# A change to a kernel

A Trainium2 kernel in raw Bass for eight cores. Each change is traced through the code before it is run; then its result is given, and at the end why.

## The inputs

From the reference program:

~~~python
kernel_name = 'mk_macaron_d1_jaxref_1024_bb3f45'
def setup_inputs(seed: int = 0):
    np.random.seed(seed)
    _w = jnp.asarray
    def _L0_attn_setup():
        import jax, jax.numpy as jnp
        import numpy as np
        B, S, E, H = (4, 4096, 1024, 16)
        D = E // H
        def _xavier(key, out_f, in_f):
            lim = float(np.sqrt(6.0 / (in_f + out_f)))
            return jax.random.uniform(key, (out_f, in_f), jnp.float32, -lim, lim)
        def _feature_map(t):
            return jax.nn.elu(t) + 1.0
        key = jax.random.key(seed)
        ks = jax.random.split(key, 9)
        x = jax.random.normal(ks[0], (B, S, E), jnp.float32)
        Wq = _xavier(ks[1], E, E)
        Wk = _xavier(ks[2], E, E)
        Wv = _xavier(ks[3], E, E)
        Wo = _xavier(ks[4], E, E)
        bq = jnp.zeros((E,), jnp.float32)
        bk = jnp.zeros((E,), jnp.float32)
        bv = jnp.zeros((E,), jnp.float32)
        bo = jnp.zeros((E,), jnp.float32)
        return {'x': x, 'Wq': Wq, 'bq': bq, 'Wk': Wk, 'bk': bk, 'Wv': Wv, 'bv': bv, 'Wo': Wo, 'bo': bo}
    _L0_attn_in = _L0_attn_setup()
    def _L0_ffn_setup():
        import jax, jax.numpy as jnp
        import numpy as np
        DIM = 1024
        MOE_HID = 512
        SHARED_HID = 2048
        N_EXPERTS = 16
        TOP_K = 2
        NORM_TOPK_PROB = True
        key = jax.random.key(seed)
        ks = jax.random.split(key, 9)
        s = 0.02
        x = jax.random.normal(ks[0], (2, 1024, DIM), dtype=jnp.float32)
        Wg = jax.random.normal(ks[1], (N_EXPERTS, DIM), dtype=jnp.float32) * s
        We_gate = jax.random.normal(ks[2], (N_EXPERTS, MOE_HID, DIM), dtype=jnp.float32) * s
        We_up = jax.random.normal(ks[3], (N_EXPERTS, MOE_HID, DIM), dtype=jnp.float32) * s
        We_down = jax.random.normal(ks[4], (N_EXPERTS, DIM, MOE_HID), dtype=jnp.float32) * s
        Ws_gate = jax.random.normal(ks[5], (SHARED_HID, DIM), dtype=jnp.float32) * s
        Ws_up = jax.random.normal(ks[6], (SHARED_HID, DIM), dtype=jnp.float32) * s
        Ws_down = jax.random.normal(ks[7], (DIM, SHARED_HID), dtype=jnp.float32) * s
        Wsg = jax.random.normal(ks[8], (1, DIM), dtype=jnp.float32) * s
        return {'x': x, 'Wg': Wg, 'We_gate': We_gate, 'We_up': We_up, 'We_down': We_down, 'Ws_gate': Ws_gate, 'Ws_up': Ws_up, 'Ws_down': Ws_down, 'Wsg': Wsg}
    _L0_ffn_in = _L0_ffn_setup()
    _d = {
        "L0_attn_x": _L0_attn_in["x"],
        "L0_attn_Wq": _L0_attn_in["Wq"],
        "L0_attn_bq": _L0_attn_in["bq"],
        "L0_attn_Wk": _L0_attn_in["Wk"],
        "L0_attn_bk": _L0_attn_in["bk"],
        "L0_attn_Wv": _L0_attn_in["Wv"],
        "L0_attn_bv": _L0_attn_in["bv"],
        "L0_attn_Wo": _L0_attn_in["Wo"],
        "L0_attn_bo": _L0_attn_in["bo"],
        "L0_ffn_Wg": _L0_ffn_in["Wg"],
        "L0_ffn_We_gate": _L0_ffn_in["We_gate"],
        "L0_ffn_We_up": _L0_ffn_in["We_up"],
        "L0_ffn_We_down": _L0_ffn_in["We_down"],
        "L0_ffn_Ws_gate": _L0_ffn_in["Ws_gate"],
        "L0_ffn_Ws_up": _L0_ffn_in["Ws_up"],
        "L0_ffn_Ws_down": _L0_ffn_in["Ws_down"],
        "L0_ffn_Wsg": _L0_ffn_in["Wsg"],
    }
    _x0 = _d["L0_attn_x"]
    _d["L0_attn_x"] = jax.random.normal(jax.random.fold_in(jax.random.key(seed), 1), (8, 2048, 1024), dtype=_x0.dtype)
    del _x0
    return _d
~~~

## The kernel

This version passes the check below. Parts that the changes do not touch are left out, as marked.

~~~python
import numpy as np
from contextlib import ExitStack
import concourse.bass as bass
import concourse.mybir as mybir
from concourse.bass_utils import run_bass_kernel_spmd
F32 = mybir.dt.float32
BF16 = mybir.dt.bfloat16
I32 = mybir.dt.int32
AF = mybir.ActivationFunctionType
ALU = mybir.AluOpType
AX = mybir.AxisListType
D = 1024
T = 2048
KC = D // 128
NCH = T // 128
HID = 512
NEXP = 16
LN_EPS = 1e-5
Z_EPS = 1e-6
BIG = 3.0e38
LANES = 3
STEPS = 16
LSTEPS = (16, 16, 15)
NSLOT = 47
NBLK = 48
NYS = (24, 23)
NROW = NSLOT * 128
SKIP = 65536.0
SUNIT = [(s % 4, s // 4) if s < 16 else (s // 4, s % 4) for s in range(64)]
S_ROUTE = (11, 3)
S_PRE = (24, 13)
S_SLOT = ([2] * 3 + [1] * 34 + [0] * 10, [2] * 14 + [1] * 23 + [0] * 10)
R_LG, R_M, R_BE, R_ROW, NRT = 1, 16, 49, 52, 74
def s_first(f, p):
    return S_PRE[f] + sum(S_SLOT[f][:p])
def blk(p):
    step = p // LANES
    return (step, NSLOT - 1 - step, 16 + step)[p % LANES]
def build():
    nc = bass.Bass("TRN2", target_bir_lowering=False)
    x_in = nc.dram_tensor("x_in", [T, D], F32, kind="ExternalInput")
    Wq_d = nc.dram_tensor("Wq_d", [128, KC * D], F32, kind="ExternalInput")
    Wk_d = nc.dram_tensor("Wk_d", [128, KC * D], F32, kind="ExternalInput")
    Wv_d = nc.dram_tensor("Wv_d", [128, KC * D], F32, kind="ExternalInput")
    Wo_d = nc.dram_tensor("Wo_d", [128, KC * D], F32, kind="ExternalInput")
    bq_d = nc.dram_tensor("bq_d", [128, KC], F32, kind="ExternalInput")
    bk_d = nc.dram_tensor("bk_d", [1, D], F32, kind="ExternalInput")
    bv_d = nc.dram_tensor("bv_d", [1, D], F32, kind="ExternalInput")
    bo_d = nc.dram_tensor("bo_d", [1, D], F32, kind="ExternalInput")
    wg_d = nc.dram_tensor("wg_d", [128, KC * 17], F32, kind="ExternalInput")
    WgA = nc.dram_tensor("WgA", [NEXP * 128, 4096], F32, kind="ExternalInput")
    WuA = nc.dram_tensor("WuA", [NEXP * 128, 4096], F32, kind="ExternalInput")
    WdA = nc.dram_tensor("WdA", [NEXP * 128, 4096], F32, kind="ExternalInput")
    Ss_d = nc.dram_tensor("Ss_d", [16, 128, 2048], F32, kind="ExternalInput")
    Wsd_d = nc.dram_tensor("Wsd_d", [128, 16 * D], F32, kind="ExternalInput")
    out = nc.dram_tensor("out", [T, D], F32, kind="ExternalOutput")
    xn_d = nc.dram_tensor("xn_d", [T, D], BF16)
    y_d = nc.dram_tensor("y_d", [NROW, D], F32)
    x1_d = nc.dram_tensor("x1_d", [T, D], F32)
    x2_d = nc.dram_tensor("x2_d", [T, D], F32)
    R1 = 16512
    R2 = R1 + 65536
    W3 = R2 + 32768
    SS = W3 + 73728
    WK = SS + 16384
    def at(name, off, shape, dtype=F32):
        return nc.alloc_sbuf_tensor_at(name, shape, dtype, offset=off)
# ... lines 68 to 72 left out
    wo = at("wo", R2, [128, KC, D], BF16)
# ... lines 74 to 82 left out
    bob = at("bob", W3 + 45056, [128, D])
    xin = [at(f"xin{i}", W3 + 49152 + 4096 * i, [128, D]) for i in range(3)]
    yg = [at(f"yg{i}", W3 + 61440 + 4096 * i, [128, D]) for i in range(3)]
    yg6 = [at(f"yg6_{i}", W3 + 4096 * i, [128, D]) for i in range(6)]
    Qf = [at(f"Qf{i}", W3 + 8192 * i, [128, KC, 512], BF16) for i in range(2)]
    x1r = [at(f"x1r{i}", off, [128, D]) for i, off in
           enumerate((W3 + 32768, W3 + 36864, W3 + 40960, W3 + 69632, WK + 12288, WK))]
    Mw = at("Mw", W3 + 49152, [128, KC, D], BF16)
    KVTbd = at("KVTbd", W3 + 65536, [128, KC, 128], BF16)
    esel = at("esel", W3 + 67584, [16, KC * 128], BF16)
    ss = [at(f"ss{i}", SS + 4096 * i, [128, 2048], BF16) for i in range(4)]
    wk = at("wk", SS, [128, KC, D], BF16)
    ysb = [at(f"ysb{i}", WK + 4096 * i, [128, D]) for i in range(2)]
    hT = at("hT", WK + 8192, [128, 512], BF16)
    ht = at("ht", WK + 9216, [128, 512], BF16)
    sg = at("sg", WK + 10240, [128, 512], BF16)
    xgT = at("xgT", WK + 11264, [128, KC, 128], BF16)
    xg = [at(f"xg{i}", WK + 13312 + 2048 * i, [128, D], BF16) for i in range(3)]
    ssg = at("ssg", WK + 19456, [128, 512], BF16)
# ... lines 102 to 118 left out
    same = at("same", WK + 11488, [128, 48])
# ... lines 120 to 144 left out
    rbf = at("rbf", WK + 18432, [16, 512], BF16)
    ksmat = at("ksmat", WK + 19456, [128, KC, 16], BF16)
    CO = WK + 21504
# ... lines 148 to 171 left out
    with ExitStack() as ctx:
        pb = [ctx.enter_context(nc.psum_tensor(f"pb{i}", [128, 512], F32)) for i in range(8)]
        xtb = pb[2][:, :].bitcast(BF16)
        htb = pb[3][:, :].bitcast(BF16)
        def sem(name):
            return ctx.enter_context(nc.semaphore(name))
        def sems(name, n):
            return [sem(f"{name}{i}") for i in range(n)]
        d_wg, d_bq, d_bo = sem("d_wg"), sem("d_bq"), sem("d_bo")
        d_xn = sem("d_xn")
        d_ss, d_gt, d_up, d_dn = sems("d_ss", 4), sems("d_gt", 3), sems("d_up", 3), sems("d_dn", 3)
        d_wsd, d_wk, d_wv, d_wq, d_wo = sem("d_wsd"), sem("d_wk"), sem("d_wv"), sem("d_wq"), sem("d_wo")
        d_yg, d_yh, d_xin = sems("d_yg", 3), sems("d_yh", 6), sems("d_xin", 6)
        d_xr = [sems("d_xra", 3), sems("d_xrb", 6)]
        d_xst, d_x1r, d_x2s, d_out = sems("d_xst", 3), sems("d_x1r", 6), sems("d_x2s", 6), sems("d_out", 6)
        d_xg, d_ys = sems("d_xg", 3), sems("d_ys", 2)
        s_c, s_nbq, s_es, s_z0 = sem("s_c"), sem("s_nbq"), sem("s_es"), sem("s_z0")
        s_bn, s_mv, s_ve, s_rs = sem("s_bn"), sem("s_mv"), sem("s_ve"), sem("s_rs")
        s_nx, s_xt, s_xe = sem("s_nx"), sem("s_xt"), sem("s_xe")
        s_lg, s_rt, s_rk = sem("s_lg"), sem("s_rt"), sem("s_rk")
        s_xz = sem("s_xz")
        s_ir, s_bh, s_tk = sem("s_ir"), sem("s_bh"), sem("s_tk")
        s_bx, s_bxe, s_g, s_u, s_sl = sem("s_bx"), sem("s_bxe"), sem("s_g"), sem("s_u"), sem("s_sl")
        s_h, s_ht, s_hte, s_d = sem("s_h"), sem("s_ht"), sem("s_hte"), sem("s_d")
        s_y0, s_y1 = sem("s_y0"), sem("s_y1")
        s_sg, s_su, s_ssl, s_hs, s_sd = sem("s_sg"), sem("s_su"), sem("s_ssl"), sem("s_hs"), sem("s_sd")
        s_ex, s_scr, s_xa, s_xb, s_x1 = sem("s_ex"), sem("s_scr"), sem("s_xa"), sem("s_xb"), sem("s_x1")
        s_k, s_kt, s_kr, s_kn, s_ke, s_kf = sem("s_k"), sem("s_kt"), sem("s_kr"), sem("s_kn"), sem("s_ke"), sem("s_kf")
        s_v, s_vv, s_kv, s_ka, s_khl = sem("s_v"), sem("s_vv"), sem("s_kv"), sem("s_ka"), sem("s_khl")
        s_ks, s_ksm, s_kvt, s_m, s_ma, s_md = sem("s_ks"), sem("s_ksm"), sem("s_kvt"), sem("s_m"), sem("s_ma"), sem("s_md")
        s_q, s_qr, s_qn, s_qe, s_qf = sem("s_q"), sem("s_qr"), sem("s_qn"), sem("s_qe"), sem("s_qf")
        s_den, s_da, s_rbf, s_r, s_qz = sem("s_den"), sem("s_da"), sem("s_rbf"), sem("s_r"), sem("s_qz")
        s_o, s_xo, s_x2 = sem("s_o"), sem("s_xo"), sem("s_x2")
        block = ctx.enter_context(nc.Block())
        def wait(e, s, v):
            if v > 0:
                e.wait_ge(s, v)
        def half(ap, n):
            return ap[:, n * 512:(n + 1) * 512]
        def ch(c):
            return slice(c * 128, (c + 1) * 128)
        def over_e(tile, ncol, n):
            return bass.AP(tile, 0, [[tile.shape[1], 128], [1, ncol], [0, n]])
        def over_c(tile, n, ncol):
            return bass.AP(tile, 0, [[tile.shape[1], 128], [0, n], [1, ncol]])
        def v3(tile, a, b):
            return bass.AP(tile, 0, [[tile.shape[1], 128], [b, a], [1, b]])
        LNF = (0, 2)
        def sd_bank(f, c):
            return (6, 0, 4)[min(c, 2) if f == 0 else c % 3]
        def landed(f, l, step):
            if l < 2:
                return 16 * (f * 17 + step + 2)
            return 16 * (f * LSTEPS[l] + step + 1)
        @block.tensor
        def _(e):
            def xt(n, c):
                i = n * 16 + c
                src = xn1[c % 2] if n == 1 else xn_tok[:, c, :]
                e.wait_ge(s_nx, i + 1)
                wait(e, s_xe, i)
                if n == 0 and c == 0:
                    e.wait_ge(s_c, 9)
                if n == 1 and c == 0:
                    e.wait_ge(s_bxe, NSLOT)
                for kc in range(KC):
                    m = e.transpose(xtb[:, ch(kc)], src[:, ch(kc)], identb[:, :])
                m.then_inc(s_xt, 1)
            def lg(f, c):
                e.wait_ge(s_xe, LNF[f] * 16 + c + 1)
                if c == 0 and f == 0:
                    e.wait_ge(d_wg, 16)
                if c == 0 and f == 1:
                    e.wait_ge(s_kvt, 2)
                for kc in range(KC):
                    m = e.matmul(pb[3][:, c * 17:c * 17 + 17], xnT[:, kc, ch(c)], wg[:, kc, :],
                                 start=(kc == 0), stop=(kc == KC - 1))
                m.then_inc(s_lg, 1)
            def rank(f):
                e.wait_ge(s_rt, f * NRT + R_M)
                if f == 1:
                    e.wait_ge(s_x2, 32)
                e.matmul(pb[4][:, 0:272], trib[:, :], rM[:, :], start=True, stop=False)
                for c in range(NCH):
                    m = e.matmul(bass.AP(pb[4], (c + 1) * 16, [[512, 128], [16, 16 - c], [1, 16]]), onesb[:, :],
                                 bass.AP(rM, c * 16, [[272, 128], [0, 16 - c], [1, 16]]),
                                 start=False, stop=(c == NCH - 1))
                m.then_inc(s_rk, 1)
            def row_list(f):
                e.wait_ge(s_rt, f * NRT + R_ROW)
                e.wait_ge(s_bh, f + 1)
                for i in range(32):
                    m = e.matmul(pb[5][:, 0:96], rowA[:, i, :], blkB[:, i, :], start=(i == 0), stop=(i == 31))
                m.then_inc(s_tk, 1)
# ... lines 266 to 282 left out
            def bxt(f, p):
                g = f * NSLOT + p
                e.wait_ge(d_xg[p % 3], 16 * (f * LSTEPS[p % 3] + p // 3 + 1))
                wait(e, s_bxe, g)
                if p == 0:
                    e.wait_ge(s_xe, LNF[f] * 16 + 16)
                for kc in range(KC):
                    m = e.transpose(xtb[:, ch(kc)], xg[p % 3][:, ch(kc)], identb[:, :])
                m.then_inc(s_bx, 1)
# ... lines 292 to 325 left out
            def hid_t(f, p):
                g = f * NSLOT + p
                e.wait_ge(s_h, g + 1)
                wait(e, s_hte, g)
                if p == 0:
                    e.wait_ge(s_rt, f * NRT + R_LG)
                for hc in range(4):
                    m = e.transpose(htb[:, ch(hc)], ht[:, ch(hc)], identb[:, :])
                m.then_inc(s_ht, 1)
# ... lines 335 to 352 left out
            def sh_down(f, c):
# ... lines 354 to 363 left out
                else:
                    e.wait_ge(s_x1, 2 * c if f == 0 else 32 + 2 * (c - 2))
                for n in range(2):
                    for hc in range(16):
# ... lines 368 to 371 left out
            def keys(c):
                e.wait_ge(s_xe, 16 + c + 1)
                if c == 0:
                    e.wait_ge(d_wk, 16)
                    e.wait_ge(s_x1, 4)
                for n in range(2):
                    wait(e, s_kt, 2 * (c - 1) + n + 1)
                    for kc in range(KC):
                        m = e.matmul(pb[n][:, :], xnTa[:, kc, ch(c)], half(wk[:, kc, :], n),
                                     start=(kc == 0), stop=(kc == KC - 1))
                    m.then_inc(s_k, 1)
            def values(c):
                if c == 0:
                    e.wait_ge(d_wv, 16)
                    e.wait_ge(s_x1, 2)
                for n in range(2):
                    wait(e, s_vv, 2 * (c - 1) + n + 1)
                    for kc in range(KC):
                        m = e.matmul(pb[6 + n][:, :], xnTa[:, kc, ch(c)], half(wv[:, kc, :], n),
                                     start=(kc == 0), stop=(kc == KC - 1))
                    m.then_inc(s_v, 1)
            def kv(c):
                e.wait_ge(s_kf, 2 * c + 2)
                e.wait_ge(s_vv, 2 * c + 2)
                if c == 0:
                    e.wait_ge(s_hte, NSLOT)
                for h in range(16):
                    p0, col = 64 * (h % 2), 64 * (h // 2)
                    m = e.matmul(pb[3][p0:p0 + 64, col:col + 64], Vsb[c % 2][:, h * 64:(h + 1) * 64],
                                 Ksb[c % 2][:, h * 64:(h + 1) * 64],
                                 start=(c == 0 and h < 2), stop=(c == NCH - 1 and h >= 14))
                m.then_inc(s_kv, 1)
            def keys_values():
                sh_down(0, 1)
                sh_down(0, 2)
                xt(1, 0)
                for c in range(NCH):
                    keys(c)
                    values(c)
                    if c + 1 < NCH:
                        xt(1, c + 1)
                    if c + 3 < NCH:
                        sh_down(0, c + 3)
                    kv(c)
            def query(t, qc):
# ... lines 417 to 422 left out
                if qc == 0:
                    e.wait_ge(s_xe, 16 + 4 * t + 4)
                for kc in range(KC):
                    m = e.matmul(pb[q % 2][:, :], wq[:, kc, ch(qc)], xnTa[:, kc, t * 512:(t + 1) * 512],
                                 start=(kc == 0), stop=(kc == KC - 1))
                m.then_inc(s_q, 1)
            def ksum():
                e.wait_ge(s_khl, 2)
                e.wait_ge(s_vv, 32)
                for kc in range(KC):
                    e.matmul(pb[6][:, kc:kc + 1], kshi[:, ch(kc)], onesb[:, 0:1], start=True, stop=False)
                    m = e.matmul(pb[6][:, kc:kc + 1], kslo[:, ch(kc)], onesb[:, 0:1], start=False, stop=True)
                m.then_inc(s_ks, 1)
            def kv_out():
                e.wait_ge(s_kvt, 2)
                e.wait_ge(d_wo, 16)
                e.wait_ge(s_x1, 32)
                for kc in range(KC):
                    for n in range(2):
                        wait(e, s_ma if n == 0 else s_md, kc)
                        e.matmul(pb[4 + n][:, :], KVTbd[:, kc, :], half(wo[:, kc, :], n),
                                 start=True, stop=True).then_inc(s_m, 1)
            def denom(t):
                e.wait_ge(s_qf, 8 * t + 8)
                e.wait_ge(s_ksm, 2)
                wait(e, s_qz, 8 * t)
                for kc in range(KC):
                    m = e.matmul(pb[6][0:16, :], ksmat[:, kc, :], Qf[t % 2][:, kc, :],
                                 start=(kc == 0), stop=(kc == KC - 1))
                m.then_inc(s_den, 1)
            def recip_rows(t, k):
                r = 8 * t + k
                e.wait_ge(s_rbf, t + 1)
                wait(e, s_qz, r - 1)
                if r == 0:
                    e.wait_ge(s_es, 1)
                    e.wait_ge(s_vv, 32)
                if k == 1:
                    e.wait_ge(s_da, t + 1)
                e.matmul(pb[7 - k % 2][:, :], esel[:, ch(k)], rbf[:, :], start=True, stop=True).then_inc(s_r, 1)
            def out_proj(t, cc, n):
                c = 4 * t + cc
                if cc == 0 and n == 0:
                    e.wait_ge(s_qz, 8 * t + 8)
                if c == 0:
                    e.wait_ge(s_ma, 8)
                    e.wait_ge(s_md, 8)
                else:
                    e.wait_ge(s_x2, 2 * (c - 1) + n + 1)
                for kc in range(KC):
                    m = e.matmul(pb[4 + n][:, :], Qf[t % 2][:, kc, ch(cc)], half(Mw[:, kc, :], n),
                                 start=(kc == 0), stop=(kc == KC - 1))
                m.then_inc(s_o, 1)
            def out_quarter(t):
                for cc in range(4):
                    for n in range(2):
                        out_proj(t, cc, n)
                        if (cc, n) == (2, 0):
                            xt(2, 4 * t)
                        if (cc, n) == (3, 0):
                            lg(1, 4 * t)
                            xt(2, 4 * t + 1)
                        if t == 2 and 2 * cc + n >= 2:
                            recip_rows(3, 2 * cc + n - 2)
                lg(1, 4 * t + 1)
                if t < 2:
                    denom(t + 1)
                else:
                    recip_rows(3, 6)
                    recip_rows(3, 7)
            def query_quarter(t):
                for qc in range(KC):
                    query(t, qc)
                    if qc >= 2:
                        recip_rows(t - 1, qc - 2)
                    if t >= 2:
                        if qc == 0:
                            xt(2, 4 * t - 6)
                        if qc == 2:
                            lg(1, 4 * t - 6)
                            xt(2, 4 * t - 5)
                        if qc == 4:
                            lg(1, 4 * t - 5)
                recip_rows(t - 1, 6)
                recip_rows(t - 1, 7)
                if t == 3:
                    denom(3)
# ... lines 510 to 563 left out
        def _(e):
            def evac(n, c):
                i = n * 16 + c
                e.wait_ge(s_xt, i + 1)
                dst = xnTa if n == 1 else xnT
                if n == 1:
                    e.wait_ge(s_sd, 2 * (c + 1))
                if n == 2 and c == 0:
                    e.wait_ge(s_m, 16)
                e.activation(dst[:, :, ch(c)], xtb.rearrange("p (k q) -> p k q", q=128), AF.Copy).then_inc(s_xe, 1)
            def s_silu(f, s):
                u = f * 64 + s
                e.wait_ge(s_sg, u + 1)
                wait(e, s_hs, u)
                e.activation(ssg[:, :], pb[6][:, :], AF.Silu).then_inc(s_ssl, 1)
            def blocks(f):
# ... lines 580 to 582 left out
                for p in range(-1, NSLOT + 1):
# ... lines 584 to 590 left out
                    if p + 1 < NSLOT:
                        e.wait_ge(s_bx, g + 2)
                        wait(e, s_u, g + 1)
                        e.activation(xgT[:, :, :], xtb.rearrange("p (k q) -> p k q", q=128),
                                     AF.Copy).then_inc(s_bxe, 1)
                    if p >= 1:
                        e.wait_ge(s_d, 2 * (g - 1) + 1)
                        wait(e, d_ys[(p - 1) % 2], 16 * (f * NYS[(p - 1) % 2] + (p - 1) // 2))
                        e.activation(half(ysb[(p - 1) % 2], 0), pb[4][:, :], AF.Copy).then_inc(s_y0, 1)
                wait(e, s_scr, 8 * f)
                e.activation(ex[:, 0:16], dl[:, :], AF.Exp).then_inc(s_ex, 1)
                e.activation(ex[:, 16:32], l16[:, :], AF.Exp, scale=-1.0).then_inc(s_ex, 1)
            def key_map(c):
                for n in range(2):
                    i = 2 * c + n
                    e.wait_ge(s_kt, i + 1)
                    wait(e, s_kf, i - 1)
                    e.activation(kr[n][:, :], kt[n][:, :], AF.Relu).then_inc(s_kr, 1)
                    e.wait_ge(s_kr, i + 1)
                    e.activation(kt[n][:, :], kt[n][:, :], AF.Relu, scale=-1.0).then_inc(s_kn, 1)
                    e.wait_ge(s_kn, i + 1)
                    e.activation(ke[n][:, :], kt[n][:, :], AF.Exp, scale=-1.0).then_inc(s_ke, 1)
            def query_map(t, qc):
                q = t * 8 + qc
                if q == 0:
                    e.wait_ge(s_kf, 32)
                    e.wait_ge(s_ke, 32)
                    e.wait_ge(s_nbq, 1)
                e.wait_ge(s_q, q + 1)
                wait(e, s_qf, q - 1)
                e.activation(kr[q % 2][:, :], pb[q % 2][:, :], AF.Relu, bias=bq[:, qc:qc + 1]).then_inc(s_qr, 1)
                wait(e, s_qe, q - 1)
                e.activation(kt[q % 2][:, :], pb[q % 2][:, :], AF.Relu, bias=nbq[:, qc:qc + 1],
                             scale=-1.0).then_inc(s_qn, 1)
                e.wait_ge(s_qn, q + 1)
                e.activation(ke[q % 2][:, :], kt[q % 2][:, :], AF.Exp, scale=-1.0).then_inc(s_qe, 1)
# ... lines 627 to 631 left out
            blocks(0)
            for c in range(NCH):
                evac(1, c)
                key_map(c)
            for qc in range(KC):
                query_map(0, qc)
            e.wait_ge(s_x1, 32)
            for kc in range(KC):
                e.wait_ge(s_m, 2 * kc + 1)
                e.activation(Mw[:, kc, 0:512], pb[4][:, :], AF.Copy).then_inc(s_ma, 1)
            for t in range(1, 4):
                for qc in range(KC):
                    query_map(t, qc)
                    if t >= 2 and qc == 0:
                        evac(2, 4 * t - 6)
                    if t >= 2 and qc == 2:
                        evac(2, 4 * t - 5)
                evac(2, 4 * t - 4)
                evac(2, 4 * t - 3)
# ... lines 651 to 663 left out
        def _(e):
            def stats(n, c, src):
# ... lines 666 to 672 left out
                if n < 2:
                    e.bn_stats(st[c % 2][:, 0, :], half(src, 0)).then_inc(s_bn, 1)
                e.bn_stats(st[c % 2][:, 1, :], half(src, 1)).then_inc(s_bn, 1)
                e.wait_ge(s_bn, 2 * i + 2)
                e.bn_aggr(mv[:, c, :], st[c % 2][:, :, :]).then_inc(s_mv, 1)
            def norm(n, c, src):
# ... lines 679 to 691 left out
                e.tensor_scalar(dst, src[:, :], mv[:, c, 0:1], rs[:, c:c + 1],
                                op0=ALU.subtract, op1=ALU.mult).then_inc(s_nx, 1)
            def s_mul(f, s):
                u = f * 64 + s
                j, t = SUNIT[s]
                if u == 64:
                    e.wait_ge(s_q, 32)
                if s == 32:
                    e.wait_ge(d_xn, 256 * (f + 1))
                e.wait_ge(s_su, u + 1)
                e.wait_ge(s_ssl, u + 1)
                e.tensor_mul(hsh[:, j, t * 512:(t + 1) * 512], ssg[:, :], pb[7][:, :]).then_inc(s_hs, 1)
            def route(f):
                b = f * NRT
                e.wait_ge(s_lg, f * 16 + 16)
                if f == 1:
                    e.wait_ge(s_qe, 32)
                    e.wait_ge(s_qf, 32)
                    e.wait_ge(s_r, 32)
                    e.wait_ge(s_den, 4)
                    e.wait_ge(s_ks, 1)
# ... lines 713 to 729 left out
                e.wait_ge(s_rt, b + 1)
                e.tensor_copy(l16[:, :], bass.AP(rL, 16, [[272, 128], [17, 16]])).then_inc(s_rt, 1)
                e.tensor_reduce(m1[:, :], L3, axis=AX.X, op=ALU.max).then_inc(s_rt, 1)
                e.wait_ge(s_rt, b + 3)
# ... lines 734 to 919 left out
            def combine_routed(f, c):
                n = (3, 6)[f]
                x, rows, landed_y = (xin, xin6)[f][c % n], (yg, yg6)[f], (d_yg, d_yh)[f]
                e.wait_ge(d_xr[f][c % n], 16 * (c // n + 1))
                e.wait_ge(landed_y[2 * c % n], 16 * (2 * c // n + 1))
                e.scalar_tensor_tensor(x[:, :], rows[2 * c % n][:, :], sc[:, c:c + 1], x[:, :],
                                       op0=ALU.mult, op1=ALU.add).then_inc(s_xa, 1)
                e.wait_ge(s_xa, f * 16 + c + 1)
                e.wait_ge(landed_y[(2 * c + 1) % n], 16 * ((2 * c + 1) // n + 1))
                e.scalar_tensor_tensor(x[:, :], rows[(2 * c + 1) % n][:, :], s2c[:, c:c + 1], x[:, :],
                                       op0=ALU.mult, op1=ALU.add).then_inc(s_xb, 1)
            def combine_shared(f, c):
                bank = sd_bank(f, c)
                x = xin[c % 3] if f == 0 else xin6[c % 6]
                e.wait_ge(s_xb, f * 16 + c + 1)
                for n in range(2):
                    e.wait_ge(s_sd, f * 32 + 2 * c + n + 1)
                    e.scalar_tensor_tensor(half(x, n), pb[bank + n][:, :], sc[:, 16 + c:17 + c],
                                           half(x, n), op0=ALU.mult, op1=ALU.add).then_inc(s_x1, 1)
            def key_bias(c, n):
                i = 2 * c + n
                e.wait_ge(s_k, i + 1)
                wait(e, s_ke, i - 1)
                if i == 0:
                    e.wait_ge(d_bo, 48)
                e.tensor_tensor(kt[n][:, :], pb[n][:, :], half(bkb, n), op=ALU.add).then_inc(s_kt, 1)
            def value_bias(c, n):
                i = 2 * c + n
                e.wait_ge(s_v, i + 1)
                wait(e, s_kv, c - 1)
                e.tensor_tensor(half(Vsb[c % 2], n), pb[6 + n][:, :], half(bvb, n), op=ALU.add).then_inc(s_vv, 1)
            def key_sum(c, n):
                i = 2 * c + n
                e.wait_ge(s_ke, i + 1)
                wait(e, s_kv, c - 1)
                wait(e, s_ka, c - 1)
                e.tensor_tensor(half(Ksb[c % 2], n), kr[n][:, :], ke[n][:, :], op=ALU.add).then_inc(s_kf, 1)
            def keys_values():
                combine_routed(0, 0)
# ... lines 959 to 980 left out
            def query_sum(t, qc):
                q = t * 8 + qc
                e.wait_ge(s_qe, q + 1)
                if t >= 2 and qc == 0:
                    e.wait_ge(s_o, 8 * (t - 1))
                if q == 0:
                    e.wait_ge(s_v, 32)
                e.tensor_tensor(Qf[t % 2][:, qc, :], kr[q % 2][:, :], ke[q % 2][:, :],
                                op=ALU.add).then_inc(s_qf, 1)
            def recip(t):
                e.wait_ge(s_den, t + 1)
                wait(e, s_rbf, t)
                if t == 0:
                    e.wait_ge(s_kv, 16)
                e.tensor_scalar(dsb[:, :], pb[6][0:16, :], Z_EPS, None, op0=ALU.add).then_inc(s_da, 1)
                e.wait_ge(s_da, t + 1)
                wait(e, s_r, 8 * t)
                with nc.allow_low_precision(reason="a cast of the float32 reciprocal, which the broadcast takes as bf16"):
                    e.reciprocal(rbf[:, :], dsb[:, :]).then_inc(s_rbf, 1)
            def q_scale(t, k):
                e.wait_ge(s_r, 8 * t + k + 1)
                e.wait_ge(s_qf, 8 * t + k + 1)
                if k == 0:
                    e.wait_ge(s_den, t + 1)
                e.tensor_tensor(Qf[t % 2][:, k, :], Qf[t % 2][:, k, :], pb[7 - k % 2][:, :],
                                op=ALU.mult).then_inc(s_qz, 1)
            def resid(c, n):
                e.wait_ge(s_o, 2 * c + n + 1)
                e.wait_ge(s_xo, c + 1)
                e.tensor_tensor(half(x1r[c % 6], n), pb[4 + n][:, :], half(x1r[c % 6], n),
                                op=ALU.add).then_inc(s_x2, 1)
                e.wait_ge(s_x2, 2 * c + n + 1)
                if n == 0:
                    if c == 0:
                        e.wait_ge(s_nx, 32)
                        e.wait_ge(s_ve, 32)
                    e.wait_ge(s_mv, 32 + c - 1)
                    e.bn_stats(st[c % 2][:, 0, :], half(x1r[c % 6], 0)).then_inc(s_bn, 1)
                else:
                    stats(2, c, x1r[c % 6])
            def out_quarter(t):
                for cc in range(4):
                    c = 4 * t + cc
                    resid(c, 0)
                    if cc:
                        norm(2, c - 1, x1r[(c - 1) % 6])
                    if t == 2 and cc >= 1:
                        q_scale(3, 2 * cc - 2)
                    resid(c, 1)
                    if t == 2 and cc >= 1:
                        q_scale(3, 2 * cc - 1)
                norm(2, 4 * t + 3, x1r[(4 * t + 3) % 6])
            def query_quarter(t):
                for qc in range(KC):
                    query_sum(t, qc)
                    if qc >= 2:
                        q_scale(t - 1, qc - 2)
                q_scale(t - 1, 6)
                q_scale(t - 1, 7)
                if t == 3:
                    recip(3)
# ... lines 1042 to 1055 left out
            keys_values()
            e.wait_ge(s_z0, 2)
            e.wait_ge(s_kv, 16)
            for i in range(2):
                e.tensor_copy(KVTbd[64 * i:64 * i + 64, :, 64 * i:64 * i + 64],
                              pb[3][64 * i:64 * i + 64, :].rearrange("p (k q) -> p k q", q=64)).then_inc(s_kvt, 1)
            for qc in range(KC):
                query_sum(0, qc)
            e.wait_ge(s_ks, 1)
            e.wait_ge(s_z0, 3)
            for i in range(2):
                e.tensor_copy(bass.AP(ksmat, 64 * i * 128 + i, [[128, 64], [18, KC]]),
                              pb[6][64 * i:64 * i + 64, 0:KC]).then_inc(s_ksm, 1)
            for kc in range(KC):
                e.wait_ge(s_m, 2 * kc + 2)
                e.tensor_copy(Mw[:, kc, 512:1024], pb[5][:, :]).then_inc(s_md, 1)
            recip(0)
            for t in range(1, 4):
                query_quarter(t)
                out_quarter(t - 1)
                if t < 3:
                    recip(t)
                if t == 3:
                    q_scale(3, 6)
                    q_scale(3, 7)
# ... lines 1081 to 1096 left out
        def _(e):
            last_row = e.to_reg(NEXP * 128 - 1)
            last_tok = e.to_reg(T - 1)
            def rstd(n, c):
                i = n * 16 + c
                e.wait_ge(s_mv, i + 1)
                if n and c == 0:
                    e.wait_ge(s_nx, n * 16)
                e.tensor_scalar(ve[:, c:c + 1], mv[:, c, 1:2], LN_EPS, None, op0=ALU.add).then_inc(s_ve, 1)
                e.wait_ge(s_ve, i + 1)
                e.tensor_tensor(rs[:, c:c + 1], ve[:, c:c + 1], mhalf[:, :], op=ALU.pow).then_inc(s_rs, 1)
            def load_ss(f, j):
                if f == 0 and j >= 4:
                    s = 12 + j - 4 if j < 8 else 4 * (j - 4) + 3
                    e.wait_ge(s_su, s + 1)
                if f == 1 and j < 4:
                    e.wait_ge(s_k, 32)
                if f == 1 and j >= 4:
                    s = 12 + j - 4 if j < 8 else 4 * (j - 4) + 3
                    e.wait_ge(s_su, 64 + s + 1)
                e.dma_start(ss[j % 4][:, :], Ss_d[j, :, :]).then_inc(d_ss[j % 4], 16)
            def fetch(dst, table, b, s):
                e.indirect_dma_start(out=dst[:, :], out_offset=None, in_=table[:, :],
                                     in_offset=bass.IndirectOffsetOnAxis(ap=idx[:, b:b + 1], axis=0),
                                     bounds_check=last_row, oob_is_err=False).then_inc(s, 16)
            def load_gate(f, p):
                l = p % LANES
                if p >= LANES:
                    e.wait_ge(s_g, f * NSLOT + p - LANES + 1)
                fetch(wgt[l], WgA, blk(p), d_gt[l])
            def load_up(f, p):
                l = p % LANES
                if p >= LANES:
                    e.wait_ge(s_u, f * NSLOT + p - LANES + 1)
                fetch(wup[l], WuA, blk(p), d_up[l])
            def load_down(f, p):
                l = p % LANES
                if p >= LANES:
                    e.wait_ge(s_d, 2 * (f * NSLOT + p - LANES + 1))
                fetch(wdn[l], WdA, blk(p), d_dn[l])
            def rows_in(f, p):
                if p == 0:
                    e.wait_ge(s_xz, f + 1)
                if p >= LANES:
                    e.wait_ge(s_bx, f * NSLOT + p - LANES + 1)
                b = blk(p)
                e.indirect_dma_start(out=xg[p % 3][:, :], out_offset=None, in_=xn_d[:, :],
                                     in_offset=bass.IndirectOffsetOnAxis(ap=tok[:, b:b + 1], axis=0),
                                     bounds_check=last_tok, oob_is_err=False).then_inc(d_xg[p % 3], 16)
            def first_experts(part):
                if part == 0:
                    e.dma_start(wgt[0][:, :], WgA[0:128, :]).then_inc(d_gt[0], 16)
                    e.dma_start(wup[0][:, :], WuA[0:128, :]).then_inc(d_up[0], 16)
                if part == 1:
                    e.dma_start(wdn[0][:, :], WdA[0:128, :]).then_inc(d_dn[0], 16)
                    e.dma_start(wgt[1][:, :], WgA[1920:2048, :]).then_inc(d_gt[1], 16)
                if part == 2:
                    e.dma_start(wup[1][:, :], WuA[1920:2048, :]).then_inc(d_up[1], 16)
                    e.dma_start(wdn[1][:, :], WdA[1920:2048, :]).then_inc(d_dn[1], 16)
            def ss_after(f, lo, hi):
                for s in range(lo, hi):
                    j, t = SUNIT[s]
                    if t == 3 and j + 4 < 16:
                        load_ss(f, j + 4)
            def dispatch(f):
                if f == 1:
                    e.wait_ge(s_m, 16)
                    e.wait_ge(s_r, 32)
                    e.wait_ge(s_o, 32)
                    e.wait_ge(d_x2s[4], 32)
                else:
# ... lines 1168 to 1198 left out
            def load_wsd(i):
                q = slice(i * 4096, i * 4096 + 4096)
                e.dma_start(wsd[:, q], Wsd_d[:, q]).then_inc(d_wsd, 16)
# ... lines 1202 to 1221 left out
            def gather(f, q):
# ... lines 1223 to 1229 left out
                if q >= n:
                    e.wait_ge(s_xa if (q - n) % 2 == 0 else s_xb, f * 16 + (q - n) // 2 + 1)
                i = k * 16 + c
                e.indirect_dma_start(out=rows[:, :], out_offset=None, in_=y_d[:, :],
# ... lines 1234 to 1245 left out
            e.iota(iotaD[:, :], pattern=[[-1, 16]], base=16, channel_multiplier=0,
                   allow_small_or_imprecise_dtypes=True).then_inc(s_c, 1)
            e.iota(iotaJ[:, :], pattern=[[128, 16]], base=0, channel_multiplier=0,
                   allow_small_or_imprecise_dtypes=True).then_inc(s_c, 1)
            e.iota(iotaB[:, :], pattern=[[128, 48]], base=0, channel_multiplier=0,
                   allow_small_or_imprecise_dtypes=True).then_inc(s_c, 1)
            e.iota(iotaP[:, :], pattern=[[0, 1]], base=0, channel_multiplier=1,
                   allow_small_or_imprecise_dtypes=True).then_inc(s_c, 1)
            e.iota(iotaC[:, :], pattern=[[0, 2], [1, 16]], base=-NCH, channel_multiplier=0,
                   allow_small_or_imprecise_dtypes=True).then_inc(s_c, 1)
            e.wait_ge(s_c, 10)
            for c in range(NCH):
# ... lines 1258 to 1267 left out
            def kacc(c):
                e.wait_ge(s_kf, 2 * c + 2)
                if c == 0:
                    e.tensor_copy(Kacc[:, :], Ksb[0][:, :]).then_inc(s_ka, 1)
                else:
                    e.wait_ge(s_ka, c)
                    e.tensor_tensor(Kacc[:, :], Kacc[:, :], Ksb[c % 2][:, :], op=ALU.add).then_inc(s_ka, 1)
# ... lines 1275 to 1286 left out
                    e.dma_start(wq.rearrange("p k o -> p (k o)"), Wq_d[:, :]).then_inc(d_wq, 16)
                if c:
                    kacc(c - 1)
            e.wait_ge(s_sd, 32)
            e.dma_start(wo.rearrange("p k o -> p (k o)"), Wo_d[:, :]).then_inc(d_wo, 16)
            e.wait_ge(s_xb, 16)
            for i in range(3):
                e.wait_ge(d_xst[i], 16 * ((18 - i) // 3))
            e.memset(KVTbd[:, :, :], 0.0).then_inc(s_z0, 1)
            e.memset(esel[:, :], 0.0).then_inc(s_z0, 1)
            e.wait_ge(s_z0, 2)
            e.affine_select(out=bass.AP(esel, 0, [[KC * 128, 16], [128, KC], [64, 2], [1, 64]]),
                            in_=bass.AP(esel, 0, [[KC * 128, 16], [128, KC], [64, 2], [1, 64]]),
                            compare_op=ALU.not_equal, fill=1.0, base=0,
                            pattern=[[-2, KC], [-1, 2], [0, 64]], channel_multiplier=1).then_inc(s_es, 1)
            kacc(NCH - 1)
            e.wait_ge(s_ka, 16)
            e.wait_ge(s_xt, 32)
            e.tensor_copy(kshi[:, :], Kacc[:, :]).then_inc(s_khl, 1)
            e.wait_ge(s_khl, 1)
            e.tensor_tensor(kslo[:, :], Kacc[:, :], kshi[:, :], op=ALU.subtract).then_inc(s_khl, 1)
            e.wait_ge(s_kv, 16)
            e.memset(ksmat[:, :, :], 0.0).then_inc(s_z0, 1)
            for j in range(4):
                load_ss(1, j)
            def resid_bias(c):
                e.wait_ge(d_x1r[c % 6], 16 * (c // 6 + 1))
                e.tensor_tensor(x1r[c % 6][:, :], x1r[c % 6][:, :], bob[:, :], op=ALU.add).then_inc(s_xo, 1)
            for c in range(4):
                resid_bias(c)
            for c in range(NCH):
                rstd(2, c)
                if c + 4 < NCH:
                    resid_bias(c + 4)
                if c == 8:
                    e.wait_ge(s_q, 32)
                    first_experts(1)
            e.wait_ge(s_o, 32)
            first_experts(0)
            for i in range(6):
                e.wait_ge(d_x2s[i], 16 * ((21 - i) // 6))
            e.wait_ge(s_nx, 48)
            first_experts(2)
            blocks(1)
# ... lines 1331 to 1333 left out
        def _(e):
            def blocks(f):
                for p in range(NSLOT):
                    g = f * NSLOT + p
                    b = blk(p)
                    e.wait_ge(s_y0, g + 1)
                    e.wait_ge(s_y1, g + 1)
                    if f and p < 2:
                        e.wait_ge(d_yg[p], 16 * 11)
                        e.wait_ge(d_yg[2], 16 * 10)
                    e.dma_start(y_d[b * 128:(b + 1) * 128, :], ysb[p % 2][:, :]).then_inc(d_ys[p % 2], 16)
            def rows_out(c):
                e.dma_start(xn_d[c * 128:(c + 1) * 128, :], xn_tok[:, c, :]).then_inc(d_xn, 16)
# ... lines 1347 to 1359 left out
            for c in range(3):
                e.dma_start(xin[c][:, :], x_in[c * 128:(c + 1) * 128, :]).then_inc(d_xr[0][c], 16)
            e.dma_start(bkb[:, :], bass.AP(bk_d, 0, [[0, 128], [1, D]])).then_inc(d_bo, 16)
            e.dma_start(bvb[:, :], bass.AP(bv_d, 0, [[0, 128], [1, D]])).then_inc(d_bo, 16)
            e.dma_start(bob[:, :], bass.AP(bo_d, 0, [[0, 128], [1, D]])).then_inc(d_bo, 16)
            for c in range(NCH):
                e.wait_ge(s_x1, 2 * c + 2)
# ... lines 1367 to 1376 left out
            for c in range(6):
                if c == 4:
                    e.wait_ge(s_kv, 16)
                if c == 5:
                    e.wait_ge(s_ks, 1)
                e.dma_start(x1r[c][:, :], x1_d[c * 128:(c + 1) * 128, :]).then_inc(d_x1r[c], 16)
            for c in range(NCH):
                e.wait_ge(s_x2, 2 * c + 2)
                e.dma_start(x2_d[c * 128:(c + 1) * 128, :], x1r[c % 6][:, :]).then_inc(d_x2s[c % 6], 16)
                if c == 0:
                    for l in range(LANES):
                        e.wait_ge(d_xg[l], 16 * LSTEPS[l])
                if c >= 1:
# ... lines 1390 to 1392 left out
                    if b + 6 < NCH:
                        e.wait_ge(d_x2s[b % 6], 16 * (b // 6 + 1))
                        e.dma_start(x1r[b % 6][:, :], x1_d[(b + 6) * 128:(b + 7) * 128, :]).then_inc(d_x1r[b % 6], 16)
            e.wait_ge(s_nx, 48)
            rows_out(NCH - 1)
# ... lines 1398 to 1415 left out
    def arr(name):
        return np.asarray(inputs[name], dtype=f)
    def rows(wt):
        k = wt.shape[0] // 128
        return np.ascontiguousarray(wt.reshape(k, 128, wt.shape[1]).transpose(1, 0, 2).reshape(128, -1))
    def experts(w):
        n_e, o, i = w.shape
        return np.ascontiguousarray(w.transpose(0, 2, 1).reshape(n_e, i // 128, 128, o)
                                    .transpose(0, 2, 1, 3).reshape(n_e * 128, -1))
    def shared_in(w):
        return w.reshape(16, 128, KC, 128).transpose(0, 3, 2, 1).reshape(16, 128, D)
# ... lines 1427 to 1451 left out
def kernel(**inputs):
    in_maps = _stage(inputs)
    nc = build()
    res = run_bass_kernel_spmd(nc, in_maps, core_ids=list(range(8)))
    out = np.stack([np.asarray(r["out"]) for r in res.results], axis=0)
    return np.ascontiguousarray(out.astype(np.float32))
~~~

## The check

Each version is built for the chip and then run in the instruction-level simulator with its race detector on. The run must end, and the outputs must be finite and agree with the reference within bounds. A version can fail by a data race, a semaphore race, a deadlock, NaN or inf, wrong values, a read of memory that it has not written, or a refusal by the build. The simulator fills memory that was never written with NaN and refuses most reads of bytes that still belong to an earlier tile.

## Change 1, to the kernel above

~~~diff
--- before.py
+++ after.py
@@ -89,7 +89,8 @@
            enumerate((W3 + 32768, W3 + 36864, W3 + 40960, W3 + 69632, WK + 12288, WK))]
     Mw = at("Mw", W3 + 49152, [128, KC, D], BF16)
     KVTbd = at("KVTbd", W3 + 65536, [128, KC, 128], BF16)
-    esel = at("esel", W3 + 67584, [16, KC * 128], BF16)
+    bo3 = at("bo3", W3 + 67584, [128, D], BF16)
+    sel3 = at("sel3", WK + 19712, [128, 128], BF16)
     ss = [at(f"ss{i}", SS + 4096 * i, [128, 2048], BF16) for i in range(4)]
     wk = at("wk", SS, [128, KC, D], BF16)
     ysb = [at(f"ysb{i}", WK + 4096 * i, [128, D]) for i in range(2)]
@@ -186,6 +187,7 @@
         d_xst, d_x1r, d_x2s, d_out = sems("d_xst", 3), sems("d_x1r", 6), sems("d_x2s", 6), sems("d_out", 6)
         d_xg, d_ys = sems("d_xg", 3), sems("d_ys", 2)
         s_c, s_nbq, s_es, s_z0 = sem("s_c"), sem("s_nbq"), sem("s_es"), sem("s_z0")
+        s_b3, s_s3 = sem("s_b3"), sem("s_s3")
         s_bn, s_mv, s_ve, s_rs = sem("s_bn"), sem("s_mv"), sem("s_ve"), sem("s_rs")
         s_nx, s_xt, s_xe = sem("s_nx"), sem("s_xt"), sem("s_xe")
         s_lg, s_rt, s_rk = sem("s_lg"), sem("s_rt"), sem("s_rk")
@@ -201,7 +203,7 @@
         s_ks, s_ksm, s_kvt, s_m, s_ma, s_md = sem("s_ks"), sem("s_ksm"), sem("s_kvt"), sem("s_m"), sem("s_ma"), sem("s_md")
         s_q, s_qr, s_qn, s_qe, s_qf = sem("s_q"), sem("s_qr"), sem("s_qn"), sem("s_qe"), sem("s_qf")
         s_den, s_da, s_rbf, s_r, s_qz = sem("s_den"), sem("s_da"), sem("s_rbf"), sem("s_r"), sem("s_qz")
-        s_o, s_xo, s_x2 = sem("s_o"), sem("s_xo"), sem("s_x2")
+        s_o, s_x2 = sem("s_o"), sem("s_x2")
         block = ctx.enter_context(nc.Block())
         def wait(e, s, v):
             if v > 0:
@@ -219,6 +221,8 @@
         LNF = (0, 2)
         def sd_bank(f, c):
             return (6, 0, 4)[min(c, 2) if f == 0 else c % 3]
+        def kv_bank(kc):
+            return (4, 2)[kc % 2]
         def landed(f, l, step):
             if l < 2:
                 return 16 * (f * 17 + step + 2)
@@ -437,10 +441,11 @@
                 e.wait_ge(s_kvt, 2)
                 e.wait_ge(d_wo, 16)
                 e.wait_ge(s_x1, 32)
+                e.wait_ge(s_xe, 32)
                 for kc in range(KC):
                     for n in range(2):
-                        wait(e, s_ma if n == 0 else s_md, kc)
-                        e.matmul(pb[4 + n][:, :], KVTbd[:, kc, :], half(wo[:, kc, :], n),
+                        wait(e, s_ma if n == 0 else s_md, kc - 1)
+                        e.matmul(pb[kv_bank(kc) + n][:, :], KVTbd[:, kc, :], half(wo[:, kc, :], n),
                                  start=True, stop=True).then_inc(s_m, 1)
             def denom(t):
                 e.wait_ge(s_qf, 8 * t + 8)
@@ -459,7 +464,7 @@
                     e.wait_ge(s_vv, 32)
                 if k == 1:
                     e.wait_ge(s_da, t + 1)
-                e.matmul(pb[7 - k % 2][:, :], esel[:, ch(k)], rbf[:, :], start=True, stop=True).then_inc(s_r, 1)
+                e.matmul(pb[7 - k % 2][:, :], bo3[0:16, ch(k)], rbf[:, :], start=True, stop=True).then_inc(s_r, 1)
             def out_proj(t, cc, n):
                 c = 4 * t + cc
                 if cc == 0 and n == 0:
@@ -467,12 +472,14 @@
                 if c == 0:
                     e.wait_ge(s_ma, 8)
                     e.wait_ge(s_md, 8)
+                    e.wait_ge(s_b3, 6)
+                    e.wait_ge(s_s3, 4)
                 else:
                     e.wait_ge(s_x2, 2 * (c - 1) + n + 1)
                 for kc in range(KC):
-                    m = e.matmul(pb[4 + n][:, :], Qf[t % 2][:, kc, ch(cc)], half(Mw[:, kc, :], n),
-                                 start=(kc == 0), stop=(kc == KC - 1))
-                m.then_inc(s_o, 1)
+                    e.matmul(pb[4 + n][:, :], Qf[t % 2][:, kc, ch(cc)], half(Mw[:, kc, :], n),
+                             start=(kc == 0), stop=False)
+                e.matmul(pb[4 + n][:, :], sel3[:, :], half(bo3, n), start=False, stop=True).then_inc(s_o, 1)
             def out_quarter(t):
                 for cc in range(4):
                     for n in range(2):
@@ -638,7 +645,7 @@
             e.wait_ge(s_x1, 32)
             for kc in range(KC):
                 e.wait_ge(s_m, 2 * kc + 1)
-                e.activation(Mw[:, kc, 0:512], pb[4][:, :], AF.Copy).then_inc(s_ma, 1)
+                e.activation(Mw[:, kc, 0:512], pb[kv_bank(kc)][:, :], AF.Copy).then_inc(s_ma, 1)
             for t in range(1, 4):
                 for qc in range(KC):
                     query_map(t, qc)
@@ -1006,7 +1013,7 @@
                                 op=ALU.mult).then_inc(s_qz, 1)
             def resid(c, n):
                 e.wait_ge(s_o, 2 * c + n + 1)
-                e.wait_ge(s_xo, c + 1)
+                e.wait_ge(d_x1r[c % 6], 16 * (c // 6 + 1))
                 e.tensor_tensor(half(x1r[c % 6], n), pb[4 + n][:, :], half(x1r[c % 6], n),
                                 op=ALU.add).then_inc(s_x2, 1)
                 e.wait_ge(s_x2, 2 * c + n + 1)
@@ -1068,7 +1075,7 @@
                               pb[6][64 * i:64 * i + 64, 0:KC]).then_inc(s_ksm, 1)
             for kc in range(KC):
                 e.wait_ge(s_m, 2 * kc + 2)
-                e.tensor_copy(Mw[:, kc, 512:1024], pb[5][:, :]).then_inc(s_md, 1)
+                e.tensor_copy(Mw[:, kc, 512:1024], pb[kv_bank(kc) + 1][:, :]).then_inc(s_md, 1)
             recip(0)
             for t in range(1, 4):
                 query_quarter(t)
@@ -1293,10 +1300,10 @@
             for i in range(3):
                 e.wait_ge(d_xst[i], 16 * ((18 - i) // 3))
             e.memset(KVTbd[:, :, :], 0.0).then_inc(s_z0, 1)
-            e.memset(esel[:, :], 0.0).then_inc(s_z0, 1)
+            e.memset(bo3[:, :], 0.0).then_inc(s_z0, 1)
             e.wait_ge(s_z0, 2)
-            e.affine_select(out=bass.AP(esel, 0, [[KC * 128, 16], [128, KC], [64, 2], [1, 64]]),
-                            in_=bass.AP(esel, 0, [[KC * 128, 16], [128, KC], [64, 2], [1, 64]]),
+            e.affine_select(out=bass.AP(bo3, 0, [[D, 16], [128, KC], [64, 2], [1, 64]]),
+                            in_=bass.AP(bo3, 0, [[D, 16], [128, KC], [64, 2], [1, 64]]),
                             compare_op=ALU.not_equal, fill=1.0, base=0,
                             pattern=[[-2, KC], [-1, 2], [0, 64]], channel_multiplier=1).then_inc(s_es, 1)
             kacc(NCH - 1)
@@ -1309,16 +1316,25 @@
             e.memset(ksmat[:, :, :], 0.0).then_inc(s_z0, 1)
             for j in range(4):
                 load_ss(1, j)
-            def resid_bias(c):
-                e.wait_ge(d_x1r[c % 6], 16 * (c // 6 + 1))
-                e.tensor_tensor(x1r[c % 6][:, :], x1r[c % 6][:, :], bob[:, :], op=ALU.add).then_inc(s_xo, 1)
-            for c in range(4):
-                resid_bias(c)
+            e.memset(sel3[:, :], 0.0).then_inc(s_s3, 1)
+            for i in range(1, 4):
+                e.wait_ge(s_s3, i)
+                e.memset(sel3[32 * i:32 * i + 1, :], 1.0).then_inc(s_s3, 1)
+            e.wait_ge(s_s3, 4)
+            e.tensor_copy(bo3[32:64, :], bob[32:64, :]).then_inc(s_b3, 1)
+            e.wait_ge(s_b3, 1)
+            e.tensor_copy(bo3[64:128, :], bob[64:128, :]).then_inc(s_b3, 1)
+            e.wait_ge(s_b3, 2)
+            e.tensor_tensor(bob[64:128, :], bob[64:128, :], bo3[64:128, :], op=ALU.subtract).then_inc(s_b3, 1)
+            e.wait_ge(s_b3, 3)
+            e.tensor_copy(bo3[64:128, :], bob[64:128, :]).then_inc(s_b3, 1)
+            e.wait_ge(s_b3, 4)
+            e.tensor_tensor(bob[96:128, :], bob[96:128, :], bo3[96:128, :], op=ALU.subtract).then_inc(s_b3, 1)
+            e.wait_ge(s_b3, 5)
+            e.tensor_copy(bo3[96:128, :], bob[96:128, :]).then_inc(s_b3, 1)
             for c in range(NCH):
                 rstd(2, c)
-                if c + 4 < NCH:
-                    resid_bias(c + 4)
-                if c == 8:
+                if c == 11:
                     e.wait_ge(s_q, 32)
                     first_experts(1)
             e.wait_ge(s_o, 32)
~~~

### Trace

**1. The hunks in order.**
- Tiles: `esel` `[16, 1024]` gives way to `bo3` `[128, 1024]` bf16 at the same offset, W3+67584. `sel3` `[128, 128]` bf16 is new at WK+19712.
- Semaphores: `s_b3` and `s_s3` are added; `s_xo` goes.
- `kv_bank(kc)` gives 4 for even kc and 2 for odd kc.
- `kv_out`: adds a wait `s_xe` 32, uses banks 4/5 and 2/3 in turn, and waits for `kc - 1`.
- `recip_rows`: reads `bo3[0:16, ch(k)]`.
- `out_proj`: waits `s_b3` 6 and `s_s3` 4, and adds a ninth matmul, `sel3` × `bo3`, that closes the group.
- ScalarE and VectorE read the `Mw` halves from the new banks.
- `resid`: waits on `d_x1r` instead of `s_xo`.
- GpSimd: `memset` and `affine_select` on `bo3`; `resid_bias` is removed; `sel3` and the three-way split of `bob` are built; `first_experts(1)` moves from c == 8 to c == 11.

**2. Space for `bo3`.** A bf16 row of 1024 is 2048 bytes, W3+67584 to W3+69632. `KVTbd` ends at W3+67584 and `x1r[3]` begins at W3+69632, so no live neighbour is touched. `esel` was only 16 partitions high; partitions 16 to 127 are newly written. The earlier tenant is `yg[1]` (W3+65536 to 69632). GpSimd waits `s_xb` 16 before the memsets, which ends the last routed combine.

**3. Space for `sel3`.** 256 bytes, WK+19712 to 19968. `ksmat` is 8·16·2 = 256 bytes and ends exactly at 19712; `rbf` ends at 19456. `ssg` (19456 to 20480) does cover it. First-phase use of `ssg` ends with the shared units, before `sh_down`; GpSimd has waited `s_sd` 32 by then. Second-phase writes are `s_silu(1, …)`, each behind `s_sg` of at least 65. Could that come before the last `sel3` read? The printed `out_quarter` and `query_quarter` contain no shared unit, and `recip_rows(3, 7)` still needs banks 6 and 7 at the end of `out_quarter(2)`. The TensorE main sequence is left out, so placing the units after `out_quarter(3)` is likely, not shown. If so, matmuls finish in program order, as the Trainium skill's TensorE page states, and `s_sg` 65 covers the reads. Other tiles at these bytes sit in omitted lines 102–144. The `sel3` memset follows GpSimd's `s_kv` 16 and `s_ka` 16 waits, so key and value tiles are finished.

**4. The `sel3` chain.** memset gives `s_s3` 1; i = 1 waits 1 and gives 2 (row 32); i = 2 waits 2 and gives 3 (row 64); i = 3 waits 3 and gives 4 (row 96). Each start is a multiple of 32 with one partition. Every byte is written before `out_proj` passes `s_s3` 4.

**5. The split, by rows.**
- Op 1: `bo3[32:64]` = bf16(b).
- Op 2: `bo3[64:128]` = bf16(b) = hi.
- Op 3: `bob[64:128]` = b − hi.
- Op 4: `bo3[64:128]` = bf16(b − hi) = mid.
- Op 5: `bob[96:128]` −= mid.
- Op 6: `bo3[96:128]` = bf16(rest).

Row 32 holds hi, row 64 mid, row 96 lo. Each op waits for the previous count, 1 to 5, so both the read-after-write and the write-after-read pairs (op 4 overwriting what op 3 read) are covered. Who delivers `bob`? It is the third `d_bo` DMA; VectorE waits `d_bo` 48 before its first `s_kt`, and `s_kf`, which GpSimd waited for, descends from that. GpSimd touches only SBUF here, and its f32 to bf16 writes are copies.

**6. The ninth matmul's value.** `sel3` has ones in rows 32, 64 and 96 and zeros elsewhere. Rows 0 to 15 of `bo3` hold 0/1 selectors, 16 to 31 zeros from the memset, and the rest finite bias parts; zero times finite adds nothing. Each output row therefore gains hi + mid + lo. K = 128, N = 512, both bf16, in the same bank as the group. The group opens with `start` at kc 0 and keeps accumulating to the last matmul, which alone raises `s_o`; `s_o` counts remain one per half.

**7. Selector and bias share a tile.** TensorE reads `bo3[0:16]` in `recip_rows(0, …)` while GpSimd may write rows 32 and up. The partitions are disjoint, so no byte is shared. Rows 0 to 15 are ordered by `s_es` 1 at r == 0, before any `out_proj`; rows 16 to 31 lie behind the `s_z0` 2 wait that precedes `affine_select`. The affine access pattern uses row length D = 1024, the true row of `bo3`.

**8. `kv_out` banks by hand.** kc 0: banks 4, 5, no wait. kc 1: banks 2, 3, `kc - 1` = 0, no wait. kc 2: banks 4, 5, waits `s_ma`/`s_md` 1, meaning kc 0 was copied out. kc 7: banks 2, 3, waits 6, meaning kc 5 was copied out. `s_m` reaches 2kc+1 and 2kc+2 as before, and readers use `kv_bank(kc)` and `+ 1`. TensorE never writes a bank whose copy is pending.

**9. What banks 2 and 3 held.** Bank 2 held the transposes of xt(1, 15); `s_xe` 32 says ScalarE has emptied it. Bank 3 held the KV sum; `s_kvt` 2 marks both VectorE copies. The next users are `xt(2, 0)` and `lg(1, 0)`, inside `out_quarter(0)`, after `out_proj` at c == 0 has waited `s_ma` 8 and `s_md` 8. The clash looked for at this spot is absent.

**10. `s_xo` replaced.** `resid(c)` waits `d_x1r[c % 6]` at 16·(c//6 + 1): c 0 → 16, c 6 → 32, c 15 → 48 on slot 3. A slot's next load is issued only after its `d_x2s` store, which needs `s_x2`, so no second DMA can help fill the count. Bias no longer comes from GpSimd, and it is added exactly once, in PSUM. All printed uses of `s_xo` are gone.

**11. Liveness.** `out_proj` needs `s_b3` 6. GpSimd reaches op 6 after `s_kv` 16, `s_xt` 32 and `s_k` 32, all raised before `kv_out`; nothing there waits on `s_o`. At c == 11, `rstd(2, 11)` follows out-projection of chunk 11, which TensorE does after query 32, so `s_q` 32 is already met. `s_xe` 32 comes from ScalarE before `query_map(0, 0)`.

**12. Later overwrites.** `first_experts(2)` and `dispatch(1)` follow `s_o` 32, which covers every `bo3` read. `s_o` also descends from `s_b3` 6, covering op 6's read of `bob`.

**13. Weighing.** No printed line leaves an access unordered, a byte unwritten or a wait unmet. The riskiest new access is `sel3` inside `ssg`'s bytes; the `s_kv` 16 and `s_sd` 32 waits close its start, and the `s_sg` wait in `s_silu` closes its end provided the unseen sequence puts shared units after `out_quarter(3)`. A second doubt is an unseen tile at the same offset. The forecast is a pass; a race on `sel3` would be the likeliest failure.

Verdict before the run: it passes the check (chance of passing: 83 in 100).

### Result

The version passed the check. It also gave the right result on a Trainium2 chip.

## Why change 1 passed

A near version failed with a data race:

~~~text
RaceCondition: Serialization hazard (Pool instruction with Q7 core 0 writing SBUF partitions 96-111 then Pool instruction with Q7 core 2 writing SBUF partitions 96-111): the earlier instruction is Pool instruction #362 and engine Pool is only synchronized with Pool instructions through #359 when the current instruction issues; two Q7 cores both reading, or both writing, the same 16 SBUF partitions at the same time can corrupt data and hang the Pool engine (seen on trn2 hardware). Make the Pool engine wait for the earlier instruction's completion before it issues the current one.
Earlier instruction:
[cut]
~~~

From that version to this one:

~~~diff
--- before.py
+++ after.py
@@ -1318,8 +1318,10 @@
                 load_ss(1, j)
             e.memset(sel3[:, :], 0.0).then_inc(s_s3, 1)
-            e.wait_ge(s_s3, 1)
-            for r in (32, 64, 96):
-                e.memset(sel3[r:r + 1, :], 1.0).then_inc(s_s3, 1)
+            for i in range(1, 4):
+                e.wait_ge(s_s3, i)
+                e.memset(sel3[32 * i:32 * i + 1, :], 1.0).then_inc(s_s3, 1)
+            e.wait_ge(s_s3, 4)
             e.tensor_copy(bo3[32:64, :], bob[32:64, :]).then_inc(s_b3, 1)
+            e.wait_ge(s_b3, 1)
             e.tensor_copy(bo3[64:128, :], bob[64:128, :]).then_inc(s_b3, 1)
             e.wait_ge(s_b3, 2)
~~~

It holds because GpSimd finishes every one-row `sel3` memset before a copy that starts on another partition. A Pool operand's Q7 cores are counted from its start partition, so `sel3[96:97]` puts core 0 on 96-111, while `bo3[64:128]` puts core 2 on 96-111. The bytes differ, but the message's rule forbids two cores writing the same 16 SBUF partitions at once. The Trainium skill's GPSIMD page agrees that consecutive Pool instructions are no barrier between cores.

The near version waited only for `s_s3` 1, then issued three row memsets and two copies. Its message says Pool was synchronized through #359 while #362 was the earlier writer. Counting from the full `sel3` memset as #359, #362 is the row-96 memset. The cut message does not name the later one, but core 2 on 96-111 means a start at 64, and the first instruction after #362 that starts there is the `bo3[64:128]` copy.

Here `e.wait_ge(s_s3, 4)` before the first copy closes that pair. The waits `s_s3` i and `s_b3` 1 to 5 order the rest, including start 64 to start 96 at `s_b3` 4. The next `rstd(2, 0)` starts at partition 0, but its `s_mv` 33 comes after `s_o`, which TensorE raises only past `s_b3` 6.

The trace in hindsight. The forecast was right, but partly for want of the real risk. Steps 4 and 5 bore on it: they listed the `s_s3` waits 1 to 3 and the `s_b3` waits, yet only as byte order, and left out GpSimd's own wait for `s_s3` 4; neither they nor step 13 asked which Q7 cores serve a start of 32, 64 or 96.

Step 3 is false in "`recip_rows(3, 7)` still needs banks 6 and 7": `7 - k % 2` with k = 7 gives bank 6 alone; bank 7 is `recip_rows(3, 6)`.

Step 3 also rested on the unseen TensorE sequence and unseen tiles near WK+19712. The pass settles in the simulator the doubt about a race on `sel3`.

To carry over. When a Pool sequence changes an operand's start partition, map its Q7 cores from that start and require a completion wait wherever a different core touches the same 16 partitions, even if the tiles differ.
